# A change to a kernel

A Trainium2 kernel in raw Bass. Each change is traced through the code before it is run; then its result is given, and at the end why.

## The inputs

From the reference program:

~~~python
kernel_name = 'mk_decoder_postln_d1_seqx_r4_2d93b8'
~~~

The reference program's inputs, by name, type and shape:

~~~text
x: float32 [4, 1024, 256]
ctx_1024: float32 [4, 64, 256]
mask_1x1xSxS2_bk1: bool [1, 1, 1024, 64]
L0_attn_Wq: float32 [256, 256]
L0_attn_bq: float32 [256]
L0_attn_Wk: float32 [256, 256]
L0_attn_bk: float32 [256]
L0_attn_Wv: float32 [256, 256]
L0_attn_bv: float32 [256]
L0_attn_Wo: float32 [256, 256]
L0_attn_bo: float32 [256]
L0_xattn_w_q: float32 [256, 256]
L0_xattn_w_k: float32 [256, 256]
L0_xattn_w_v: float32 [256, 256]
L0_xattn_w_o: float32 [256, 256]
L0_ffn_w_gate: float32 [1024, 256]
L0_ffn_w_up: float32 [1024, 256]
L0_ffn_w_down: float32 [256, 1024]
~~~

## The kernel

This version passes the check below. Parts that the changes do not touch are left out, as marked.

~~~python
from contextlib import ExitStack
import concourse.bass as bass
from concourse import mybir
F32 = mybir.dt.float32
BF16 = mybir.dt.bfloat16
U8 = mybir.dt.uint8
ALU = mybir.AluOpType
ACT = mybir.ActivationFunctionType
AX = mybir.AxisListType
P = 128
BANK = 512
NBANK = 8
EPS = 1e-5
QMIN = 1e-5
QMAX = 127.0
ROUND = 1.5 * 2.0 ** 23
NEG = -1e30
OFF = -2.0 ** 100
Q_PART = [0, 0, 1, 1, 0, 2]
# ... lines 20 to 26 stand in the diff
        self.sem, self.setup, self.per = sem, setup, per
    def at(self, b, n):
        return n if b is None else b * self.per + (self.setup + n)
class Unit:
    def __init__(self, kind, idx, taker, nbank=1, beside=False):
        self.kind, self.idx, self.taker, self.nbank, self.beside = kind, idx, taker, nbank, beside
        self.maxima = []
class Plan:
    def __init__(self, units):
        pos, owner, self.count = 0, [None] * NBANK, {"act": 0, "dve": 0}
        self.beside = [u for u in units if u.beside]
        self.units, self.made = [u for u in units if not u.beside], 0
        self.find = {(u.kind, u.idx): u for u in units}
        for u in self.beside + self.units:
# ... lines 41 to 48 left out
            u.ready = self.made
# ... lines 50 to 56 left out
def decoder_layer(nc, x, ctx, mask, Wq, bq, Wk, bk, Wv, bv, Wo, bo, Xq, Xk, Xv, Xo, Wgate, Wup, Wdown, out):
    NB, T, C = x.shape
    TK = ctx.shape[1]
    H = 16
    D = C // H
    F = Wgate.shape[0]
    TB, CC, FC = T // P, C // P, F // P
# ... lines 64 to 66 left out
    QC = T // BANK
    TH = BANK // P
# ... lines 69 to 72 left out
    WCOUNT = 1.0 / (F * C)
    SLOTS = 4
    assert P % D == 0 and T % BANK == 0 and 2 * TK == P and SH % 32 == 0 and C == 2 * P
    pieces = [(t, e, h) for e in range(CC) for t in range(2) for h in range(QC)]
    NP = len(pieces)
    assert NP == CC * SLOTS
    def projected(beside):
        return ([Unit("xT", (c, h), "dve", beside=beside) for h in range(QC) for c in range(CC)]
# ... lines 81 to 89 left out
    def batch_units(following):
        units = projected(True) if following else []
        for h in range(QC):
            units += [Unit("yT", (c, h), "act") for c in range(CC)]
            units += [Unit("o", t, "dve") for t in range(h * TH, (h + 1) * TH)]
        v_units = [Unit("v", t, "dve") for t in range(TB)] if following else []
        def queries(h):
            return [Unit("x1T", (c, h), "act") for c in range(CC)] + [Unit("q2", (e, h), "act") for e in range(CC)]
        def maxima(h):
            return [Unit("max2", (t, e), "dve") for t in range(h * TH, (h + 1) * TH) for e in range(CC)]
        units += v_units[:TH] + queries(0) + v_units[TH:TH + 2] + maxima(0) + v_units[TH + 2:] + queries(1)
        units += [Unit("max2T", 0, "dve")]
        for p, m in zip(range(H // 2), maxima(1)):
            units += [Unit("score2", (p, 0), "act"), m]
        units += [Unit("max2T", 1, "dve")]
        pv2 = [(g, h) for h in range(QC) for g in range(NG)]
        for n, (g, h) in enumerate(pv2):
            units += [Unit("pv2", (g, h), "act")]
            units += [Unit("turn2", pv2[n - 1], "dve")] if n else []
            if (g, h) == (0, 1):
                units += [Unit("y2T", (c, 0), "act") for c in range(CC)] + [Unit("o2", t, "dve") for t in range(TH)]
            scores = {(0, 0): (0,), (1, 0): (1,), (2, 0): (2,), (3, 0): (3,), (0, 1): (4, 5), (1, 1): (6, 7)}
            units += [Unit("score2", (p, 1), "act") for p in scores.get((g, h), ())]
        units += [Unit("turn2", pv2[-1], "dve")]
        units += [Unit("y2T", (c, 1), "act") for c in range(CC)] + [Unit("o2", t, "dve") for t in range(TH, TB)]
        units += [Unit("xqT", (c, 0), "act") for c in range(CC)]
        for t in range(TB + LAG_D):
            if t == TH:
# ... lines 118 to 122 left out
            if t >= LAG_D:
                units += [Unit("down", t - LAG_D, "dve")]
# ... lines 125 to 130 left out
    for g in range(NG):
        for c in range(QC):
# ... lines 133 to 153 left out
    for u in whole.units:
        n = PACE_AT.get((u.kind, u.idx), PACE.get(u.kind, 0))
# ... lines 156 to 158 left out
    for g, c, kb, off, diag, first, last in steps:
        n = {0: 5, P: 3, 2 * P: 2, 3 * P: 2}[off]
        max_work.append(late[:n])
        late = late[n:]
    assert not late and not any(max_work[EARLY * SPG:])
    PRE_AT = [EARLY * SPG + 2 * n for n in range(len(whole.beside))]
    pre_work = [[whole.beside[PRE_AT.index(n)]] if n in PRE_AT else [] for n in range(NS)]
    x_v = x.rearrange("b (t p) c -> b p t c", p=P)
    out_v = out.rearrange("b (t p) c -> b p t c", p=P)
    scratch = nc.dram_tensor("parts_dram", [2, 3, C, T], BF16).ap()
    with ExitStack() as st:
        def sb(name, shape, dt=F32):
            return st.enter_context(nc.sbuf_tensor(name, shape, dt))
        wq, wk, wv, wo = (sb(f"w_{n}", [P, CC, C]) for n in "qkvo")
        xw = [sb(f"xw_{n}", [P, CC, C]) for n in "qkvo"]
# ... lines 174 to 180 stand in the diff
        maskT = sb("maskT", [TK, T], BF16)
        off_id = sb("off_id", [TK, HC, TK], BF16)
        pick = sb("pick", [H, H, TK], BF16)
        headmask = sb("headmask", [P, HC])
        half = sb("half", [P, TH])
        round_c, unround_c = sb("round_c", [P, 1]), sb("unround_c", [P, 1])
        wsum, wmean, wscale = sb("wsum", [P, 3]), sb("wmean", [P, 3]), sb("wscale", [P, 3])
        wdq = sb("wdq", [P, 3])
        xt = sb("xt", [P, TB, C])
        y = sb("y", [P, TB, C])
        xT = sb("xT", [P, CC, T])
        ctx_t = sb("ctx_t", [P, C])
# ... lines 193 to 196 left out
        q_stack, k_stack = sb("q_stack", [P, H, T], BF16), sb("k_stack", [P, H, T], BF16)
# ... lines 198 to 206 left out
        stats, mv = sb("stats", [P, TB, 6]), sb("mv", [P, TB, 2])
        veps, rstd = sb("veps", [P, TB]), sb("rstd", [P, TB])
# ... lines 209 to 213 left out
        CT = CC * T
        probs_f = probs[:].rearrange("p s h q -> p (s h q)")
        def view(at, n, dt=F32):
# ... lines 217 to 224 left out
        turned = region[:, CT:2 * CT].rearrange("p (c t) -> p c t", c=CC)
# ... lines 226 to 235 left out
        raw = [xt[:].rearrange("p t c -> p (t c)"), view(0, CT), view(4 * F, CT)]
        xraw = [view(2 * F + n * CC * C, CC * C) for n in range(4)]
# ... lines 238 to 240 left out
        ps = st.enter_context(nc.psum_tensor("ps", [P, NBANK, BANK], F32))
        def bank_h(k):
            return ps[:, k, :].bitcast(BF16)
        def sem(name, setup=0, per=0):
            return Signal(st.enter_context(nc.semaphore(name)), setup, per)
        kq_loaded = sem("kq_loaded")
        v_loaded = sem("v_loaded")
        xw_loaded = sem("xw_loaded")
        wo_loaded = sem("wo_loaded")
        ffn_loaded = sem("ffn_loaded")
        pool_ready = sem("pool_ready")
        consts_ready = sem("consts_ready")
        bias_scaled = sem("bias_scaled")
        mask_ready = sem("mask_ready")
        wsum_ready = sem("wsum_ready")
        wscale_ready = sem("wscale_ready")
# ... lines 257 to 262 stand in the diff
        act_taken = sem("act_taken", prologue.count["act"], whole.count["act"])
        dve_taken = sem("dve_taken", prologue.count["dve"], whole.count["dve"])
        high_ready = sem("high_ready", 0, NP)
        rest_ready = sem("rest_ready", 0, NP)
        mid_ready = sem("mid_ready", 0, NP)
        low_ready = sem("low_ready", 0, NP)
        part_stored = [sem(f"part_stored{n}", 0, 16 * NP // SLOTS) for n in range(SLOTS)]
        stack_loaded = [sem(f"stack_loaded{e}", 0, 16 * 2 * len(Q_PART)) for e in range(CC)]
        max_scores = sem("max_scores", 0, NM * NG)
        max_taken = sem("max_taken", 0, NM * NG)
        shift_ready = sem("shift_ready", 0, NG)
        shift_turned = sem("shift_turned", 0, NG)
        shift_loaded = sem("shift_loaded", 0, 16 * HG * NG)
        scores_ready = sem("scores_ready", 0, 2 * NS)
        probs_ready = sem("probs_ready", 0, 2 * NS)
        probs_masked = sem("probs_masked", 0, diag_count[-1])
        mask_begun = st.enter_context(nc.semaphore("mask_begun"))
        pv_done = sem("pv_done", 0, NS)
        o_copied = sem("o_copied", 0, NG * QC)
# ... lines 282 to 289 stand in the diff
        veps_ready = sem("veps_ready", 0, 3 * QC)
        rstd_ready = sem("rstd_ready", 0, 3 * QC)
        normed = sem("normed", 0, 3 * TB)
        dve_small = sem("dve_small", 0, 2 * QC + 2 * TB)
        x_scaled = sem("x_scaled", 0, QC)
        x_rounded = sem("x_rounded", 0, QC)
        dq_ready = sem("dq_ready", 0, QC)
        dq_d_ready = sem("dq_d_ready", 0, TB)
        xq_ready = sem("xq_ready", 0, QC)
        hid_scaled = sem("hid_scaled", 0, TB)
        hid_rounded = sem("hid_rounded", 0, TB)
        hq_ready = sem("hq_ready", 0, TB)
        stored = sem("stored", 16, 16)
        block = st.enter_context(nc.Block())
        @block.sync
        def _(sp):
            def store_parts(bt, e):
                for n, (t, e_n, h) in enumerate(pieces):
                    if e_n == e:
                        sp.wait_ge(low_ready.sem, low_ready.at(bt, n + 1))
                        sp.dma_start(scratch[t, :, e * P:(e + 1) * P, h * BANK:(h + 1) * BANK].rearrange("i p q -> p i q"),
                                     parts[n % SLOTS]).then_inc(part_stored[n % SLOTS].sem, 16)
            def load_stacks(b, bt, e):
                for m in range(SLOTS):
                    sp.wait_ge(part_stored[m].sem, part_stored[m].at(bt, 16 * (e + 1)))
                for t, (stack, order) in enumerate(((k_stack, K_PART), (q_stack, Q_PART))):
                    if b is not None and t == 1 and e == CC - 1:
                        sp.wait_ge(xq_ready.sem, xq_ready.at(b, QC))
                    for j, i in enumerate(order):
                        sp.dma_start(stack[j * D:(j + 1) * D, e * HC:(e + 1) * HC, :],
                                     scratch[t, i, e * P:(e + 1) * P, :].rearrange("(h d) n -> d h n", d=D)
                                     ).then_inc(stack_loaded[e].sem, 16)
            def load_shift(bt, g):
                sp.wait_ge(shift_turned.sem, shift_turned.at(bt, g + 1))
# ... lines 324 to 338 stand in the diff
            for r in range(2):
# ... lines 340 to 345 stand in the diff
                             src.rearrange("(c p) n -> p c n", p=P)).then_inc(ffn_loaded.sem, 16)
            for e in range(CC):
                store_parts(0, e)
# ... lines 349 to 358 stand in the diff
                    for e in range(CC):
# ... lines 360 to 367 stand in the diff
                    for g in range(EARLY):
                        load_shift(b + 1, g)
                sp.wait_ge(normed.sem, normed.at(b, 3 * TB))
                sp.dma_start(out_v[b], xt[:]).then_inc(stored.sem, 16)
            with sp.Fori(0, NB - 1) as b:
                batch(b, whole, True)
            batch(NB - 1, final, False)
            sp.wait_ge(stored.sem, (NB + 1) * stored.per)
        @block.gpsimd
        def _(pool):
            n_const = [0]
            def made(ins):
# ... lines 380 to 388 left out
            made(pool.memset(ones[:], 1.0))
# ... lines 390 to 394 left out
                                    pattern=[[0, HC], [-1, TK]], channel_multiplier=1))
            made(pool.memset(pick[:], 0.0))
            made(pool.affine_select(out=pick[:], in_=pick[:], compare_op=ALU.not_equal, fill=1.0, base=0,
                                    pattern=[[-1, H], [0, TK]], channel_multiplier=1))
            made(pool.memset(headmask[:], 1.0))
            made(pool.affine_select(out=headmask[:], in_=headmask[:], compare_op=ALU.is_ge, fill=0.0, base=0,
                                    pattern=[[-D, HC]], channel_multiplier=1))
            made(pool.affine_select(out=headmask[:], in_=headmask[:], compare_op=ALU.is_ge, fill=0.0, base=D - 1,
                                    pattern=[[D, HC]], channel_multiplier=-1))
            made(pool.memset(half[:], -0.5))
            made(pool.memset(k_stack[SH:SH + 1, :, :], 1.0))
            made(pool.memset(shift[:], -NEG))
# ... lines 407 to 419 stand in the diff
                        pool.sem_inc(mask_begun)
                        blk = probs[:, n % 3, :, 0:P]
                        pool.affine_select(out=blk, in_=blk, compare_op=ALU.is_ge, fill=0.0, base=0,
# ... lines 423 to 437 stand in the diff
        @block.tensor
        def _(pe):
            def turn(u, src):
                c, h = u.idx
                for i in range(TH):
                    mm = pe.transpose(ps[:, u.bank, i * P:(i + 1) * P], src[:, h * TH + i, c * P:(c + 1) * P], ident[:])
                return mm
            def project(k, w, src, e, h):
                for d in range(CC):
# ... lines 447 to 456 stand in the diff
                if u.free["act"]:
                    pe.wait_ge(act_taken.sem, act_taken.at(b, u.free["act"]))
# ... lines 459 to 465 stand in the diff
                    mm = turn(u, x_next)
                elif kind == "kq":
                    t, e, h = pieces[u.idx]
                    if b is None and u.idx == 0:
                        pe.wait_ge(kq_loaded.sem, 64)
                    pe.wait_ge(dve_taken.sem, dve_taken.at(b, find["xT", (CC - 1, h)].taken))
# ... lines 472 to 478 stand in the diff
                    for d in range(CC):
                        mm = pe.transpose(ps[:, k, d * P:(d + 1) * P], ctx_t[:, d * P:(d + 1) * P], ident[:])
                elif kind == "k2":
                    pe.wait_ge(act_taken.sem, act_taken.at(b, find["ctxT", 0].taken))
                    for d in range(CC):
                        mm = pe.matmul(ps[:, k, 0:TK], xw[1][:, d, u.idx * P:(u.idx + 1) * P], ctxT[:, d, 0:TK],
                                       start=(d == 0), stop=(d == CC - 1))
                elif kind == "v2":
                    for d in range(CC):
                        mm = pe.matmul(ps[:, k, 0:C], ctxT[:, d, :], xw[2][:, d, :],
                                       start=(d == 0), stop=(d == CC - 1))
                elif kind == "xwT":
                    pe.wait_ge(xw_loaded.sem, 80)
                    src = xraw[u.idx].rearrange("p (c n) -> p c n", c=CC)
                    for d in range(CC):
                        for e in range(CC):
                            at = d * C + e * P
                            mm = pe.transpose(ps[:, k, at:at + P], src[:, e, d * P:(d + 1) * P], ident[:])
# ... lines 497 to 501 left out
                elif kind == "wsum":
                    pe.wait_ge(wsum_ready.sem, 1)
                    mm = pe.matmul(ps[:, k, 0:3], ones[:], wsum[:], start=True, stop=True)
                elif kind == "wT":
                    n, d = u.idx
                    pe.wait_ge(tern_ready.sem, n + 1)
                    src = tern[n].rearrange("p (f d) -> p f d", f=FC)
                    for f in range(FC):
                        mm = pe.transpose(bank_h(k)[:, f * P:(f + 1) * P], src[:, f, d * P:(d + 1) * P], ident_h[:])
                elif kind == "wdT":
                    pe.wait_ge(tern_ready.sem, 3)
                    src = tern[2].rearrange("p (o f) -> p o f", o=CC)
                    for f in range(FC):
                        mm = pe.transpose(bank_h(k)[:, f * P:(f + 1) * P],
                                          src[:, u.idx, f * P:(f + 1) * P], ident_h[:])
                elif kind == "yT":
                    pe.wait_ge(y_ready.sem, y_ready.at(b, NG * QC))
# ... lines 519 to 525 stand in the diff
                elif kind == "q2":
                    pe.wait_ge(act_taken.sem, act_taken.at(b, find["x1T", (CC - 1, u.idx[1])].taken))
                    mm = project(k, xw[0], turned, *u.idx)
                elif kind == "max2":
                    t, e = u.idx
                    pe.wait_ge(act_taken.sem, act_taken.at(b, find["q2", (e, t // TH)].taken))
                    pe.matmul(ps[:, k, :], q2h[:, e, t * P:(t + 1) * P], k2h[:, e, :, :].rearrange("p h k -> p (h k)"),
                              start=True, stop=False)
                    mm = pe.matmul(ps[:, k, :], maskT[:, t * P:(t + 1) * P], off_id[:].rearrange("p h k -> p (h k)"),
                                   start=False, stop=True)
                elif kind == "max2T":
                    h = u.idx
                    pe.wait_ge(dve_taken.sem, dve_taken.at(b, find["max2", ((h + 1) * TH - 1, CC - 1)].taken))
                    for i in range(TH):
                        mm = pe.transpose(bank_h(k)[0:H, i * P:(i + 1) * P], shift2[:, h * TH + i, :], ident_h[:])
                elif kind == "score2":
                    p, h = u.idx
                    pe.wait_ge(dve_taken.sem, dve_taken.at(b, find["max2T", h].taken))
                    e, i = 2 * p // HC, 2 * p % HC
                    q = slice(h * BANK, (h + 1) * BANK)
# ... lines 546 to 551 left out
                elif kind == "pv2":
                    g, h = u.idx
                    pe.wait_ge(act_taken.sem, act_taken.at(b, find["score2", (2 * g + 1, h)].taken))
# ... lines 555 to 558 left out
                elif kind == "turn2":
                    n = pv2_order.index(u.idx)
                    pe.wait_ge(act_taken.sem, act_taken.at(b, find["pv2", u.idx].taken))
                    for i in range(TH):
                        mm = pe.transpose(ps[:, k, i * P:(i + 1) * P], o_sb[:, n % 2, i * P:(i + 1) * P], ident[:])
                elif kind == "y2T":
                    pe.wait_ge(dve_taken.sem, dve_taken.at(b, find["turn2", (NG - 1, u.idx[1])].taken))
                    mm = turn(u, y)
                elif kind == "o2":
                    pe.wait_ge(act_taken.sem, act_taken.at(b, find["y2T", (CC - 1, u.idx // TH)].taken))
                    mm = project_tokens(u, xw[3], turned)
                elif kind == "xqT":
                    c, h = u.idx
                    pe.wait_ge(xq_ready.sem, xq_ready.at(b, h + 1))
                    for i in range(TH):
                        mm = pe.transpose(bank_h(k)[:, i * P:(i + 1) * P], xq[:, h * TH + i, c * P:(c + 1) * P], ident_h[:])
                elif kind in ("gate", "up"):
                    pe.wait_ge(act_taken.sem, act_taken.at(b, find["xqT", (CC - 1, u.idx // TH)].taken))
# ... lines 577 to 585 left out
                elif kind == "down":
                    pe.wait_ge(act_taken.sem, act_taken.at(b, find["hT", u.idx].taken))
                    for f in range(FC):
                        mm = pe.matmul(ps[:, k, 0:C], hT[:, u.idx % 2, f, :], downT[:, f, :],
                                       start=(f == 0), stop=(f == FC - 1))
                mm.then_inc(unit_ready.sem, 1)
# ... lines 592 to 607 left out
            def scores(b, n, pair):
                g, c, kb, off, diag, first, last = steps[n]
# ... lines 610 to 617 left out
            def outputs(b, n):
                g, c, kb, off, diag, first, last = steps[n]
# ... lines 620 to 622 left out
                if first and g > 0:
                    pe.wait_ge(y_ready.sem, y_ready.at(b, (g - 1) * QC + c + 1))
                for i in range(HG):
                    mm = pe.matmul(ps[DV * i:DV * (i + 1), 4 + c, off:BANK], v_aug[:, kb, g * HG + i, :],
                                   probs[:, n % 3, i, 0:BANK - off], start=first, stop=last)
                mm.then_inc(pv_done.sem, 1)
            def attention(b, plan):
                pe.wait_ge(act_taken.sem, act_taken.at(b, 0))
                pe.wait_ge(dve_taken.sem, dve_taken.at(b, 0))
                for n in range(NS + 3):
# ... lines 633 to 649 left out
                    if n - 3 in ends:
# ... lines 651 to 653 left out
                        for i in range(TH):
                            mm = pe.transpose(ps[:, 4 + c, i * P:(i + 1) * P], o_sb[:, m % 2, i * P:(i + 1) * P], ident[:])
                        mm.then_inc(o_turned.sem, 1)
                    if plan.beside and n < NS:
                        for u in pre_work[n]:
                            if u is plan.beside[0]:
                                pe.wait_ge(max_taken.sem, max_taken.at(b, max_taken.per))
                            make(b, b + 1, plan, u)
            pe.wait_ge(pool_ready.sem, 2)
            for u in prologue.units:
                if u.kind == "xwT" and u.idx == 0:
                    pe.wait_ge(consts_ready.sem, 1)
                make(None, 0, prologue, u)
            pe.wait_ge(act_taken.sem, prologue.count["act"])
            pe.wait_ge(dve_taken.sem, prologue.count["dve"])
# ... lines 669 to 675 stand in the diff
                    make(b, b + 1, whole, u)
                    for g, i in u.maxima:
                        max_unit(b + 1, g, i)
            attention(NB - 1, final)
            for u in final.units:
                make(NB - 1, None, final, u)
        @block.scalar
        def _(act):
            def take(b, bt, plan, u):
                act.wait_ge(unit_ready.sem, unit_ready.at(b, u.ready))
                kind, k, find = u.kind, u.bank, plan.find
                if kind in ("yT", "x1T", "y2T"):
                    c, h = u.idx
                    ins = act.activation(turned[:, c, h * BANK:(h + 1) * BANK], ps[:, k, :], ACT.Copy)
# ... lines 690 to 701 left out
                elif kind == "q2":
# ... lines 703 to 706 left out
                    for dst in (q2h, q2T):
                        ins = act.activation(dst[:, e, h * BANK:(h + 1) * BANK], ps[:, k, :], ACT.Copy, scale=SCALE)
                elif kind == "score2":
                    p, h = u.idx
                    if h > 0:
                        act.wait_ge(unit_ready.sem, unit_ready.at(b, find["pv2", (p // 2, h - 1)].ready))
                    ins = act.activation(p2[:, p, :], ps[:, k, :], ACT.Exp)
                elif kind == "pv2":
                    n = pv2_order.index(u.idx)
                    if n >= 2:
                        act.wait_ge(unit_ready.sem, unit_ready.at(b, find["turn2", pv2_order[n - 2]].ready))
# ... lines 718 to 721 left out
                elif kind == "gate":
                    if u.idx >= 2:
                        act.wait_ge(dve_taken.sem, dve_taken.at(b, find["up", u.idx - 2].taken))
                    if u.idx % TH == 0:
                        act.wait_ge(dq_ready.sem, dq_ready.at(b, u.idx // TH + 1))
                    ins = act.activation(gated[:, u.idx % 2, :], ps[:, k:k + 2, :].rearrange("p n f -> p (n f)"),
                                         ACT.Silu, scale=dq_g[:, u.idx:u.idx + 1])
                elif kind == "hT":
                    if u.idx >= 2:
                        act.wait_ge(unit_ready.sem, unit_ready.at(b, find["down", u.idx - 2].ready))
# ... lines 732 to 737 left out
            def hidden_whole(b, plan, t):
                act.wait_ge(hid_rounded.sem, hid_rounded.at(b, t + 1))
                if t >= 2:
                    act.wait_ge(unit_ready.sem, unit_ready.at(b, plan.find["hT", t - 2].ready))
                act.activation(hq[:, t % 2, :], hid[:, t % 2, :], ACT.Identity, bias=unround_c[:, 0:1]
                               ).then_inc(hq_ready.sem, 1)
            def whole_tokens(b, h):
                act.wait_ge(x_scaled.sem, x_scaled.at(b, h + 1))
                for t in range(h * TH, (h + 1) * TH):
                    ins = act.activation(xqr[:, t, :], xt[:, t, :], ACT.Identity, bias=round_c[:, 0:1], scale=qs[:, t:t + 1])
                ins.then_inc(x_rounded.sem, 1)
                act.wait_ge(x_rounded.sem, x_rounded.at(b, h + 1))
                act.activation(xq[:, h * TH:(h + 1) * TH, :].rearrange("p t c -> p (t c)"),
                               xqr[:, h * TH:(h + 1) * TH, :].rearrange("p t c -> p (t c)"), ACT.Identity,
                               bias=unround_c[:, 0:1]).then_inc(xq_ready.sem, 1)
            def units(b, bt, plan):
                for u in plan.units:
                    if u.kind == "xqT" and u.idx[0] == 0:
                        whole_tokens(b, u.idx[1])
                    if u.taker == "act":
                        take(b, bt, plan, u)
                    if u.kind == "up" and u.idx >= 1:
                        round_hidden(b, u.idx - 1)
                        hidden_whole(b, plan, u.idx - 1)
                    if u.kind == "hT" and u.idx == TB - LAG_T:
                        round_hidden(b, TB - 1)
                        hidden_whole(b, plan, TB - 1)
            def attention(b):
                for n in range(NS + 2):
                    if n < NS:
                        g, c, kb, off, diag, first, last = steps[n]
# ... lines 769 to 783 left out
            with act.Fori(0, NB - 1) as b:
                attention(b)
                units(b, b + 1, whole)
            attention(NB - 1)
            units(NB - 1, None, final)
        @block.vector
        def _(dve):
            def high(b, bt, plan, n):
                if n >= SLOTS:
                    dve.wait_ge(part_stored[n % SLOTS].sem, part_stored[n % SLOTS].at(bt, 16 * (n // SLOTS)))
                dve.wait_ge(dve_taken.sem, dve_taken.at(b, plan.find["kq", n].taken))
                dve.tensor_copy(parts[n % SLOTS][:, 0, :], full[:, n % 2, :]).then_inc(high_ready.sem, 1)
            def rest(bt, n):
# ... lines 797 to 799 left out
                dve.tensor_tensor(rests[:, n % 2, :], full[:, n % 2, :], parts[n % SLOTS][:, 0, :], ALU.subtract
                                  ).then_inc(rest_ready.sem, 1)
            def middle_low(bt, n):
# ... lines 803 to 805 left out
                dve.tensor_tensor(parts[n % SLOTS][:, 2, :], rests[:, n % 2, :], parts[n % SLOTS][:, 1, :], ALU.subtract
                                  ).then_inc(low_ready.sem, 1)
            def prepare(b, bt, plan, u):
                take(b, bt, plan, u)
                if u.kind == "kq":
# ... lines 811 to 813 left out
                    high(b, bt, plan, n)
# ... lines 815 to 819 left out
            def normalise(b, m, src, g, c, ready):
                o = src.rearrange("p (n d) -> p n d", d=DV)
                dve.reciprocal(rden[:, m % 2, :], o[:, :, D]).then_inc(rden_ready.sem, 1)
                dve.wait_ge(rden_ready.sem, rden_ready.at(b, m + 1))
                dve.tensor_tensor(
                    y[:, c * TH:(c + 1) * TH, g * HG * D:(g + 1) * HG * D].rearrange("p i (h d) -> p i h d", d=D),
                    o[:, :, 0:D].rearrange("p (i h) d -> p i h d", h=HG),
                    rden[:, m % 2, :].rearrange("p (i h) -> p i h", h=HG).unsqueeze(3).broadcast_to([P, TH, HG, D]),
                    ALU.mult).then_inc(ready.sem, 1)
            def take(b, bt, plan, u):
                dve.wait_ge(unit_ready.sem, unit_ready.at(b, u.ready))
                kind, k, find = u.kind, u.bank, plan.find
# ... lines 832 to 834 left out
                elif kind == "kq":
# ... lines 836 to 842 left out
                    ins = dve.tensor_scalar(full[:, n % 2, :], ps[:, k, :], scale, bias[:, e:e + 1], ALU.mult, ALU.add)
                elif kind == "v":
                    ins = dve.tensor_tensor(v_aug[:, u.idx, :, 0:D], ps[:, k, 0:C].rearrange("p (h d) -> p h d", d=D),
                                            bv_b[:].rearrange("p (h d) -> p h d", d=D), ALU.add)
                elif kind == "k2":
                    for dst in (k2h, k2):
                        ins = dve.tensor_tensor(dst[:, u.idx, :, :], ps[:, k, 0:TK].unsqueeze(1).broadcast_to([P, HC, TK]),
                                                headmask[:].unsqueeze(2).broadcast_to([P, HC, TK]), ALU.mult)
                elif kind == "v2":
                    src = ps[:, k, 0:C].rearrange("p (n i d) -> p n i d", i=2, d=D)
                    dve.tensor_copy(v2[0:TK, :, 0, 0:D], src[0:TK, :, 0, :])
                    ins = dve.tensor_copy(v2[TK:P, :, 1, 0:D], src[TK:P, :, 1, :])
# ... lines 855 to 860 stand in the diff
                    ins = dve.tensor_reduce(shift2[:, t, e * HC:(e + 1) * HC],
                                            ps[:, k, :].rearrange("p (h k) -> p h k", k=TK), AX.X, ALU.max, negate=True)
                elif kind == "max2T":
                    ins = dve.tensor_copy(shift2T[0:H, u.idx * BANK:(u.idx + 1) * BANK], bank_h(k)[0:H, 0:BANK])
                elif kind == "turn2":
                    g, h = u.idx
                    normalise(b, NG * QC + pv2_order.index(u.idx), ps[:, k, :], g, h, dve_taken)
                    return
                elif kind == "up":
                    t = u.idx
                    dve.wait_ge(act_taken.sem, act_taken.at(b, find["gate", t].taken))
                    if t >= 2:
                        dve.wait_ge(hq_ready.sem, hq_ready.at(b, t - 1))
                    ins = dve.scalar_tensor_tensor(hid[:, t % 2, :], ps[:, k:k + 2, :].rearrange("p n f -> p (n f)"),
                                                   dq_u[:, t:t + 1], gated[:, t % 2, :], ALU.mult, ALU.mult)
                elif kind == "down":
                    t = u.idx
                    dve.wait_ge(dq_d_ready.sem, dq_d_ready.at(b, t + 1))
                    ins = dve.scalar_tensor_tensor(xt[:, t, :], ps[:, k, 0:C], dq_d[:, t:t + 1], xt[:, t, :],
                                                   ALU.mult, ALU.add)
                ins.then_inc(dve_taken.sem, 1)
            def norm_stats(b, i, h, summed):
                dve.wait_ge(dve_taken.sem, dve_taken.at(b, summed.taken))
                for t in range(h * TH, (h + 1) * TH):
                    ins = dve.bn_stats(stats[:, t, :], xt[:, t, :])
                ins.then_inc(stats_made.sem, 1)
                dve.wait_ge(stats_made.sem, stats_made.at(b, i * QC + h + 1))
                dve.sem_inc(aggregate_begun)
                for t in range(h * TH, (h + 1) * TH):
                    ins = dve.bn_aggr(mv[:, t, :], stats[:, t, :])
                ins.then_inc(stats_ready.sem, 1)
# ... lines 892 to 897 stand in the diff
                ins.then_inc(dve_small.sem, 1)
                dve.wait_ge(dve_small.sem, dve_small.at(b, small[0]))
            def quantise(b, h):
                half_t = slice(h * TH, (h + 1) * TH)
                dve.wait_ge(normed.sem, normed.at(b, TB + (h + 1) * TH))
                link(b, dve.tensor_reduce(amax[:, half_t], xt[:, half_t, :], AX.X, ALU.max, apply_absolute_value=True))
                link(b, dve.reciprocal(qs[:, half_t], amax[:, half_t]))
                dve.tensor_scalar(qs[:, half_t], qs[:, half_t], 1.0 / QMIN, QMAX, ALU.min, ALU.mult
                                  ).then_inc(x_scaled.sem, 1)
                dve.tensor_scalar(dq_g[:, half_t], amax[:, half_t], QMIN, wdq[:, 0:1], ALU.max, ALU.mult)
                dve.tensor_scalar(dq_u[:, half_t], amax[:, half_t], QMIN, wdq[:, 1:2], ALU.max, ALU.mult
                                  ).then_inc(dq_ready.sem, 1)
            def hidden_quantum(b, plan, t):
                dve.wait_ge(dve_taken.sem, dve_taken.at(b, plan.find["up", t].taken))
                link(b, dve.tensor_reduce(amax2[:, t:t + 1], hid[:, t % 2, :], AX.X, ALU.max, apply_absolute_value=True))
                link(b, dve.reciprocal(qs2[:, t:t + 1], amax2[:, t:t + 1]))
                dve.tensor_scalar(qs2[:, t:t + 1], qs2[:, t:t + 1], 1.0 / QMIN, QMAX, ALU.min, ALU.mult
                                  ).then_inc(hid_scaled.sem, 1)
                dve.tensor_scalar(dq_d[:, t:t + 1], amax2[:, t:t + 1], QMIN, wdq[:, 2:3], ALU.max, ALU.mult
# ... lines 917 to 924 left out
                if i == NM - 1:
                    dve.wait_ge(max_taken.sem, max_taken.at(b, n + 1))
                    dve.tensor_tensor(shift_h[:].rearrange("p (h t) -> p h t", t=TB), shift[:, g % 2, 0, :, :],
                                      shift[:, g % 2, 1, :, :], ALU.min).then_inc(shift_ready.sem, 1)
                    dve.wait_ge(shift_ready.sem, shift_ready.at(b, g + 1))
                    if g > 0:
                        dve.wait_ge(shift_loaded.sem, shift_loaded.at(b, 16 * HG * g))
                    dve.transpose(shiftT[:], shift_h[:]).then_inc(shift_turned.sem, 1)
            def attention(b, plan):
                for n in range(NS + 3):
                    for g, i in max_work[n] if n < NS else []:
                        take_max(b, g, i)
                    if n - 3 in ends:
# ... lines 938 to 945 stand in the diff
                            prepare(b, b + 1, plan, u)
            def units(b, bt, plan):
                small[0] = 0
# ... lines 949 to 955 stand in the diff
                    if u.kind == "wsum":
                        dve.wait_ge(ffn_loaded.sem, 48)
                        for n in range(3):
                            ins = dve.tensor_reduce(wsum[:, n:n + 1], raw[n], AX.X, ALU.add, apply_absolute_value=True)
                        ins.then_inc(wsum_ready.sem, 1)
                    if u.kind in ("xT", "kq"):
                        prepare(b, bt, plan, u)
                    elif u.taker == "dve":
                        take(b, bt, plan, u)
                    if u.kind == "wsum":
# ... lines 966 to 985 stand in the diff
                        take_max(bt, g, i)
            def ternary(u):
                dve.wait_ge(dve_taken.sem, u.taken)
                dve.tensor_scalar(wdq[:], wmean[:], 1.0 / QMAX, None, ALU.mult)
                dve.reciprocal(wscale[:], wmean[:]).then_inc(wscale_ready.sem, 1)
                dve.wait_ge(wscale_ready.sem, 1)
                for n in range(3):
                    ins = dve.tensor_scalar(raw[n], raw[n], wscale[:, n:n + 1], ROUND, ALU.mult, ALU.add)
                ins.then_inc(tern_step.sem, 1)
                dve.wait_ge(tern_step.sem, 1)
                for n in range(3):
                    ins = dve.tensor_scalar(raw[n], raw[n], -ROUND, 1.0, ALU.add, ALU.min)
                ins.then_inc(tern_step.sem, 1)
                dve.wait_ge(tern_step.sem, 2)
                for n in range(3):
                    if n == 2:
                        dve.wait_ge(tern_ready.sem, 2)
                    dve.tensor_scalar(tern[n], raw[n], -1.0, None, ALU.max).then_inc(tern_ready.sem, 1)
            dve.memset(v_aug[:, :, :, D:DV], 1.0)
            dve.wait_ge(kq_loaded.sem, 64)
            dve.tensor_scalar(bqs_c[:], bq_c[:], SCALE, None, ALU.mult).then_inc(bias_scaled.sem, 1)
            units(None, 0, prologue)
            for g in range(EARLY):
                for i in range(NM):
                    take_max(0, g, i, SETUP_MAX_BANKS)
# ... lines 1011 to 1018 stand in the diff
def kernel(**inputs):
    import numpy as np
    import concourse.bacc as bacc
    from concourse.bass_utils import run_bass_kernel_spmd
    nc = bacc.Bacc("TRN2", target_bir_lowering=False, num_devices=1)
    arrays, args = {}, []
    for name in _INS:
        a = np.ascontiguousarray(inputs[name])
        arrays[f"in_{name}"] = a
        args.append(nc.dram_tensor(f"in_{name}", a.shape, mybir.dt.from_np(a.dtype), kind="ExternalInput").ap())
    shape = inputs["x"].shape
    args.append(nc.dram_tensor("out_x", shape, F32, kind="ExternalOutput").ap())
# ... lines 1031 to 1033 left out
~~~

## The check

Each version is built for the chip and then run in the instruction-level simulator with its race detector on. The run must end, and the outputs must be finite and agree with the reference within bounds. A version can fail by a data race, a semaphore race, a deadlock, NaN or inf, wrong values, a read of memory that it has not written, or a refusal by the build. The simulator fills memory that was never written with NaN and refuses most reads of bytes that still belong to an earlier tile.

## Change 1, to the kernel above

~~~diff
--- before.py
+++ after.py
@@ -20,7 +20,7 @@
 K_PART = [0, 1, 0, 1, 2, 0]
 MAX_BANK = 6
 PACE = {"o": 1, "v": 1, "score2": 2, "pv2": 1, "turn2": 1, "o2": 1}
-PACE_AT = {("down", 5): 3, ("down", 6): 3, **{("score2", (p, 0)): 3 for p in range(8)}}
+PACE_AT = {("down", 5): 3, ("down", 7): 3, **{("score2", (p, 0)): 3 for p in range(8)}}
 SETUP_MAX_BANKS = 4
 class Signal:
     def __init__(self, sem, setup, per):
@@ -174,7 +174,7 @@
         gateT, upT = sb("gateT", [P, CC, F], BF16), sb("upT", [P, CC, F], BF16)
         downT = sb("downT", [P, FC, C], BF16)
         bq_c, bk_c, bqs_c = sb("bq_c", [P, CC]), sb("bk_c", [P, CC]), sb("bqs_c", [P, CC])
-        bv_b, bo_b = sb("bv_b", [P, C]), sb("bo_b", [P, C])
+        bv_b, bo_r = sb("bv_b", [P, C]), sb("bo_r", [1, C])
         ident, ident_h = sb("ident", [P, P]), sb("ident_h", [P, P], BF16)
         ones = sb("ones", [P, P])
         causal = sb("causal", [P, P], BF16)
@@ -257,6 +257,7 @@
         tern_step = sem("tern_step")
         tern_ready = sem("tern_ready")
         x_loaded = sem("x_loaded", 0, 16)
+        first_loaded = sem("first_loaded")
         res_loaded = sem("res_loaded", 0, 16)
         ctx_loaded = sem("ctx_loaded", 0, 32)
         unit_ready = sem("unit_ready", prologue.made, whole.made)
@@ -282,8 +283,6 @@
         o_turned = sem("o_turned", 0, NG * QC)
         rden_ready = sem("rden_ready", 0, 2 * NG * QC)
         y_ready = sem("y_ready", 0, NG * QC)
-        biased = sem("biased", 0, 1)
-        apply_begun = st.enter_context(nc.semaphore("apply_begun"))
         aggregate_begun = st.enter_context(nc.semaphore("aggregate_begun"))
         stats_made = sem("stats_made", 0, 3 * QC)
         stats_ready = sem("stats_ready", 0, 3 * QC)
@@ -324,15 +323,14 @@
                 row = q_stack[SH:SH + 1, g * HG:(g + 1) * HG, :].rearrange("o h (t i q) -> o i (h t) q", i=HG, q=P // HG)
                 for i in range(HG):
                     sp.dma_start(row[:, i], shiftT[i * 32:(i + 1) * 32, :]).then_inc(shift_loaded.sem, 16)
-            sp.dma_start(y[:], x_v[0]).then_inc(res_loaded.sem, 16)
+            sp.dma_start(y[:], x_v[0]).then_inc(first_loaded.sem, 16)
             for dst, src in ((wk, Wk), (wq, Wq)):
                 sp.dma_start(dst[:], src.rearrange("(c p) n -> p c n", p=P)).then_inc(kq_loaded.sem, 16)
             for dst, src in ((bq_c, bq), (bk_c, bk)):
                 sp.dma_start(dst[:], src.rearrange("(c p) -> p c", p=P),
                              allow_slow_non_contiguous=True).then_inc(kq_loaded.sem, 16)
             sp.dma_start(wv[:], Wv.rearrange("(c p) n -> p c n", p=P)).then_inc(v_loaded.sem, 16)
-            for dst, src in ((bv_b, bv), (bo_b, bo)):
-                sp.dma_start(dst[:], src.partition_broadcast(P)).then_inc(v_loaded.sem, 16)
+            sp.dma_start(bv_b[:], bv.partition_broadcast(P)).then_inc(v_loaded.sem, 16)
             for dst, src in zip(xraw, (Xq, Xk, Xv, Xo)):
                 sp.dma_start(dst.rearrange("p (c n) -> p c n", c=CC),
                              src.rearrange("(c p) n -> p c n", p=P)).then_inc(xw_loaded.sem, 16)
@@ -340,6 +338,7 @@
                 sp.dma_start(ctx_t[r * TK:(r + 1) * TK, :], ctx[0]).then_inc(ctx_loaded.sem, 16)
             sp.dma_start(mask_raw.rearrange("p (t k) -> p t k", k=TK),
                          mask[0, 0].rearrange("(t p) k -> p t k", p=P)).then_inc(xw_loaded.sem, 16)
+            sp.dma_start(bo_r[:], bo.rearrange("(o c) -> o c", o=1)).then_inc(wo_loaded.sem, 16)
             sp.dma_start(wo[:], Wo.rearrange("(c p) n -> p c n", p=P)).then_inc(wo_loaded.sem, 16)
             for dst, src in zip(raw, (Wgate, Wup, Wdown)):
                 sp.dma_start(dst.rearrange("p (c n) -> p c n", n=src.shape[1]),
@@ -349,10 +348,13 @@
                 load_stacks(None, 0, e)
             for g in range(EARLY):
                 load_shift(0, g)
+            sp.wait_ge(tern_ready.sem, 3)
             sp.sem_inc(stored.sem, stored.setup)
             def batch(b, plan, following):
                 if following:
                     sp.dma_start(x_next, x_v[b + 1]).then_inc(x_loaded.sem, 16)
+                sp.wait_ge(stored.sem, stored.at(b, 0))
+                sp.dma_start(xt[:], x_v[b]).then_inc(res_loaded.sem, 16)
                 for g in range(EARLY, NG):
                     load_shift(b, g)
                 if following:
@@ -360,8 +362,7 @@
                         store_parts(b + 1, e)
                         if e == 0:
                             load_stacks(b, b + 1, e)
-                    sp.wait_ge(unit_ready.sem, unit_ready.at(b, plan.find["y2T", (CC - 1, QC - 1)].ready))
-                    sp.dma_start(y[:], x_v[b + 1]).then_inc(res_loaded.sem, 16)
+                    sp.wait_ge(unit_ready.sem, unit_ready.at(b, plan.find["yT", (0, 0)].ready))
                     for r in range(2):
                         sp.dma_start(ctx_t[r * TK:(r + 1) * TK, :], ctx[b + 1]).then_inc(ctx_loaded.sem, 16)
                     load_stacks(b, b + 1, CC - 1)
@@ -407,13 +408,7 @@
             made(pool.memset(v2[:], 0.0))
             made(pool.memset(v2[0:TK, :, 0, D:DV], 1.0))
             pool.memset(v2[TK:P, :, 1, D:DV], 1.0).then_inc(consts_ready.sem, 1)
-            pool.wait_ge(v_loaded.sem, 48)
-            pool.wait_ge(tern_ready.sem, 3)
             def batch(b):
-                pool.wait_ge(res_loaded.sem, res_loaded.at(b, 16))
-                pool.wait_ge(stored.sem, stored.at(b, 0))
-                pool.tensor_tensor(xt[:], y[:], bo_b[:].unsqueeze(1).broadcast_to([P, TB, C]), ALU.add
-                                   ).then_inc(biased.sem, 1)
                 for n, (g, c, kb, off, diag, first, last) in enumerate(steps):
                     if diag:
                         pool.wait_ge(probs_ready.sem, probs_ready.at(b, 2 * n + 2))
@@ -423,15 +418,9 @@
                                            pattern=[[0, HG], [1, P]], channel_multiplier=-1
                                            ).then_inc(probs_masked.sem, 1)
                 for i in range(3 * QC):
-                    first = (i % QC) * TH
-                    half_t = slice(first, first + TH)
+                    half_t = slice((i % QC) * TH, (i % QC + 1) * TH)
                     pool.wait_ge(veps_ready.sem, veps_ready.at(b, i + 1))
                     pool.tensor_tensor(rstd[:, half_t], veps[:, half_t], half[:], ALU.pow).then_inc(rstd_ready.sem, 1)
-                    pool.wait_ge(rstd_ready.sem, rstd_ready.at(b, i + 1))
-                    pool.sem_inc(apply_begun)
-                    for t in range(first, first + TH):
-                        pool.tensor_scalar(xt[:, t, :], xt[:, t, :], mv[:, t, 0:1], rstd[:, t:t + 1],
-                                           ALU.subtract, ALU.mult).then_inc(normed.sem, 1)
             with pool.Fori(0, NB - 1) as b:
                 batch(b)
             batch(NB - 1)
@@ -447,10 +436,10 @@
                     mm = pe.matmul(ps[:, k, :], w[:, d, e * P:(e + 1) * P],
                                    src[:, d, h * BANK:(h + 1) * BANK], start=(d == 0), stop=(d == CC - 1))
                 return mm
-            def project_tokens(u, w, src):
+            def project_tokens(u, w, src, start=True):
                 for d in range(CC):
                     mm = pe.matmul(ps[:, u.bank, 0:C], src[:, d, u.idx * P:(u.idx + 1) * P], w[:, d, :],
-                                   start=(d == 0), stop=(d == CC - 1))
+                                   start=(start and d == 0), stop=(d == CC - 1))
                 return mm
             def make(b, bt, plan, u):
                 kind, k, find = u.kind, u.bank, plan.find
@@ -459,7 +448,7 @@
                 if u.free["dve"]:
                     pe.wait_ge(dve_taken.sem, dve_taken.at(b, u.free["dve"]))
                 if kind == "xT" and b is None:
-                    pe.wait_ge(res_loaded.sem, 16)
+                    pe.wait_ge(first_loaded.sem, 16)
                     mm = turn(u, y)
                 elif kind == "xT":
                     pe.wait_ge(x_loaded.sem, x_loaded.at(b, 16))
@@ -472,7 +461,7 @@
                     mm = project(k, (wk, wq)[t], xT, e, h)
                 elif kind == "v":
                     if b is None and u.idx == 0:
-                        pe.wait_ge(v_loaded.sem, 48)
+                        pe.wait_ge(v_loaded.sem, 32)
                     mm = project_tokens(u, wv, xT)
                 elif kind == "ctxT":
                     pe.wait_ge(ctx_loaded.sem, ctx_loaded.at(bt, 32))
@@ -519,7 +508,8 @@
                     mm = turn(u, y)
                 elif kind == "o":
                     pe.wait_ge(act_taken.sem, act_taken.at(b, find["yT", (CC - 1, u.idx // TH)].taken))
-                    mm = project_tokens(u, wo, turned)
+                    pe.matmul(ps[:, k, 0:C], ones[0:1, :], bo_r[:], start=True, stop=False)
+                    mm = project_tokens(u, wo, turned, start=False)
                 elif kind == "x1T":
                     pe.wait_ge(normed.sem, normed.at(b, (u.idx[1] + 1) * TH))
                     mm = turn(u, xt)
@@ -669,7 +659,7 @@
             for g in range(EARLY):
                 for i in range(NM):
                     max_unit(0, g, i, SETUP_MAX_BANKS)
-            pe.wait_ge(wo_loaded.sem, 16)
+            pe.wait_ge(wo_loaded.sem, 32)
             with pe.Fori(0, NB - 1) as b:
                 attention(b, whole)
                 for u in whole.units:
@@ -855,6 +845,8 @@
                 elif kind == "wsum":
                     ins = dve.tensor_scalar(wmean[:], ps[:, k, 0:3], WCOUNT, QMIN, ALU.mult, ALU.max)
                 elif kind in ("o", "o2"):
+                    if kind == "o" and u.idx == 0:
+                        dve.wait_ge(res_loaded.sem, res_loaded.at(b, 16))
                     ins = dve.tensor_tensor(xt[:, u.idx, :], ps[:, k, 0:C], xt[:, u.idx, :], ALU.add)
                 elif kind == "max2":
                     t, e = u.idx
@@ -892,6 +884,11 @@
                 dve.wait_ge(stats_ready.sem, stats_ready.at(b, i * QC + h + 1))
                 dve.tensor_scalar(veps[:, h * TH:(h + 1) * TH], mv[:, h * TH:(h + 1) * TH, 1], EPS, None, ALU.add
                                   ).then_inc(veps_ready.sem, 1)
+            def norm_apply(b, i, h):
+                dve.wait_ge(rstd_ready.sem, rstd_ready.at(b, i * QC + h + 1))
+                for t in range(h * TH, (h + 1) * TH):
+                    dve.tensor_scalar(xt[:, t, :], xt[:, t, :], mv[:, t, 0:1], rstd[:, t:t + 1],
+                                      ALU.subtract, ALU.mult).then_inc(normed.sem, 1)
             small = [0]
             def link(b, ins):
                 small[0] += 1
@@ -938,8 +935,6 @@
                         m = ends.index(n - 3)
                         g, c = steps[n - 3][0:2]
                         dve.wait_ge(o_turned.sem, o_turned.at(b, m + 1))
-                        if m == 0:
-                            dve.wait_ge(biased.sem, biased.at(b, 1))
                         normalise(b, m, ps[:, 4 + c, :], g, c, y_ready)
                     if plan.beside and n < NS:
                         for u in pre_work[n]:
@@ -949,7 +944,7 @@
                 for u in plan.units:
                     at = (u.kind, u.idx)
                     if u.kind == "v" and b is None and u.idx == 0:
-                        dve.wait_ge(v_loaded.sem, 48)
+                        dve.wait_ge(v_loaded.sem, 32)
                     if u.kind == "xwT" and u.idx == 0:
                         dve.wait_ge(xw_loaded.sem, 80)
                         dve.tensor_copy(mask_h, mask_raw).then_inc(mask_ready.sem, 1)
@@ -966,20 +961,29 @@
                         ternary(u)
                     if at == ("o", TH - 1):
                         norm_stats(b, 0, 0, u)
+                    if at == ("o", TH + 1):
+                        norm_apply(b, 0, 0)
                     if at == ("o", TB - 1):
                         norm_stats(b, 0, 1, u)
+                    if at == ("q2", (0, 0)):
+                        norm_apply(b, 0, 1)
                     if at == ("o2", TH - 1):
                         norm_stats(b, 1, 0, u)
                     if at == ("score2", (7, 1)):
+                        norm_apply(b, 1, 0)
                         quantise(b, 0)
                     if at == ("o2", TB - 1):
                         norm_stats(b, 1, 1, u)
                     if u.kind == "up":
                         hidden_quantum(b, plan, u.idx)
+                        if u.idx == 0:
+                            norm_apply(b, 1, 1)
                         if u.idx == 1:
                             quantise(b, 1)
                     if at == ("down", TH - 1):
                         norm_stats(b, 2, 0, u)
+                    if at == ("down", TH):
+                        norm_apply(b, 2, 0)
                     if at == ("down", TB - 1):
                         norm_stats(b, 2, 1, u)
                     for g, i in u.maxima:
@@ -1011,8 +1015,10 @@
             with dve.Fori(0, NB - 1) as b:
                 attention(b, whole)
                 units(b, b + 1, whole)
+                norm_apply(b, 2, 1)
             attention(NB - 1, final)
             units(NB - 1, None, final)
+            norm_apply(NB - 1, 2, 1)
 _INS = ["x", "ctx_1024", "mask_1x1xSxS2_bk1", "L0_attn_Wq", "L0_attn_bq", "L0_attn_Wk", "L0_attn_bk", "L0_attn_Wv",
         "L0_attn_bv", "L0_attn_Wo", "L0_attn_bo", "L0_xattn_w_q", "L0_xattn_w_k", "L0_xattn_w_v", "L0_xattn_w_o",
         "L0_ffn_w_gate", "L0_ffn_w_up", "L0_ffn_w_down"]
~~~

### Trace

1. Diff in order.
- `PACE_AT`: three max units move from `("down", 6)` to `("down", 7)`.
- `bo_b [P, C]` becomes `bo_r [1, C]`.
- New `first_loaded`; `biased` and `apply_begun` are removed.
- SP: the `y` load increments `first_loaded`; `v_loaded` loses one DMA, `wo_loaded` gains one. `tern_ready >= 3` is awaited before `stored` gets its 16. Each batch loads `xt` from `x_v[b]`; the load of `y` from `x_v[b + 1]` goes. The wait before `ctx_t` moves from `y2T` to `yT (0, 0)`.
- Pool: the bias add and the normalisation of `xt` go.
- PE: constants 32/32, a one-row bias matmul in `o`, a `start` parameter.
- DVE: a `res_loaded` wait at `o` 0, `norm_apply` at six places, the `biased` wait gone.

2. Pace. The number of slices is unchanged, 3 + 3. PE runs `max_unit` after each unit and DVE runs `take_max` from the same `u.maxima`, so both lists move together. The lines that fill `maxima` (156-158) and the rest of `max_unit` are left out. SP's `load_shift(b + 1, g)` precedes its `normed` wait; DVE performs `take_max` at `down` 7 and then the last `norm_apply`, with no wait on the store. No cycle arises.

3. DMA counts. `v_loaded` has `wv` and `bv_b`: 2 × 16 = 32, and PE and DVE both await 32. `wo_loaded` has `bo_r` and `wo`: 32, awaited once by PE before its loop. `first_loaded` has one DMA, awaited at 16. `kq_loaded` keeps four, 64. Each is a full count, which is what the Trainium skill's DMA page requires before data may be read.

4. `xt` load. Who used these bytes before? `raw[0]` is `xt`, holding `Wgate`. DVE rewrites it in `ternary` and reads it last for `tern[0]`; `tern_ready` reaches 3 after that, and SP awaits 3. `tern`'s placement is left out, but the removed pool write of `xt` had the same `tern_ready >= 3` condition, so the change adds no earlier write there. For b = 0, `stored.at(0, 0)` = 16, supplied by the `sem_inc`. For b = 1 it is 32, requiring the store of batch 0. For the last batch it is 16·NB. The output DMA has read `xt` before the overwrite, and it itself waited for `normed` 24(b+1), behind all DVE work on `xt`.

5. Reads of the new `xt`. The first reader is `take` of `o` 0: `dve.wait_ge(res_loaded.sem, res_loaded.at(b, 16))`, 16 for b = 0, 32 for b = 1. The next increment cannot come early, since its DMA waits for the store of the present batch. `o` 1 to 7 follow on the same queue. Closed there.

6. `y` without the `biased` wait. That wait protected pool's read of `y`, which no longer exists. The remaining early reader is PE's prologue `turn(u, y)`; its `unit_ready` is awaited by DVE in the prologue, before `normalise` with m = 0 writes. In later batches, `y2T` of half 1 is read by PE, then ACT, then `o2` on PE, and DVE takes `o2`; only then does the next attention write `y`. Ordered.

7. The bias matmul. `ones[0:1, :]` is K = 1, M = 128, F32, and `bo_r[:]` is K = 1, N = 256, F32, both at partition 0. The output is 256 columns of one bank. `start=True, stop=False`, then d = 0 with `start=(False and ...)` and d = 1 with `stop=True`. The PSUM page's rule is kept: the first matmul clears, the rest add. `ones` is filled by pool before `consts_ready` and was already used by PE in `wsum`. The result is y·Wo + bo on every row; adding `x` gives the former sum. `v` and `o2` keep the default start. The reader of PSUM waits for the last matmul's increment.

8. Normalisation counters. T = 1024 follows from the half structure (`QC` = 2, `TH` = 4, `TB` = 8). `norm_apply` waits for `i * QC + h + 1`: 1, 2, 3, 4, 5, 6; pool makes them in that order with halves 0, 1, 0, 1, 0, 1. `normed` rises 4, 8, ..., 24, agreeing with x1T (4, 8), quantise (12, 16) and store (24).

9. Does each apply come before its consumer? Stats 0/0 at `o` 3, apply at `o` 5, while x1T half 0 follows `o` 7. Apply 0/1 comes at `q2 (0, 0)`, which the DVE loop visits though ACT takes it; x1T half 1 stands later, and DVE waits for nothing of q2. Stats 1/0 at `o2` 3; `score2 (7, 1)` comes at pv2 (1, 1), after it, and apply precedes `quantise(0)`. Stats 1/1 at `o2` 7, apply at `up` 0, `quantise(1)` at `up` 1, before the xqT pair of half 1 at t = 4. Stats 2/0 at `down` 3, apply at `down` 4. Stats 2/1 at `down` 7, apply after `units`. Pool's only prerequisite is `veps_ready`, always issued earlier on DVE.

10. Same-engine hazards, since the VectorE page says a DRAIN does not make read-after-write safe. `mv` is awaited through `stats_ready`; `veps` reaches pool through `veps_ready`; `rstd` returns through `rstd_ready`. `xt` before apply was awaited by `summed.taken` and `stats_made`. `xt` after apply: `o2` hangs on the chain normed, x1T, q2, ..., y2T, o2; `down` follows quantise's `normed` wait. Could pool overwrite `rstd` half 0 while apply 0/0 reads it? Pool needs `veps_ready` 3, incremented by a DVE instruction behind apply, with waits between. The next `bn_aggr` over `mv` likewise stands behind o2 takes. The added loop lacks a `sem_inc` after its wait; DVE is strict FIFO, so later iterations cannot pass the first.

11. The earlier SP wait. `ctx_t` for b + 1 may be overwritten once `ctxT` for b has read it. That happened in batch b - 1 or the prologue, before `yT (0, 0)` on PE. But `load_stacks(b, b + 1, CC - 1)` now also comes earlier. It writes heads 8-15 of `k_stack`; the readers are attention's score and max matmuls, all before yT on PE, and matmuls complete in order. The unit maxima read for b + 1 only. The `q_stack` half keeps its own `xq_ready` wait, which protects the temporaries there. Whether any view lies over `k_stack` is in lines left out; nothing printed shows one.

12. Space is unchanged, given the reservation for `[1, C]`. No removed name (`bo_b`, `biased`, `apply_begun`) survives in printed code.

13. Weighing: no fault was found. The riskiest new access is the `xt` DMA, closed by `sp.wait_ge(stored.sem, stored.at(b, 0))` with the preceding `tern_ready` wait; second is the earlier `k_stack` load, dependent on unprinted aliases. The forecast is that the version should pass.

Verdict before the run: it passes the check (chance of passing: 83 in 100).

### Result

The version passed the check.

## Why change 1 passed

A near version failed with a data race:

~~~text
RaceCondition: Single-core race (core 0)
WRITE(k_stack) without proper synchronization with prior op READ(k_stack) which is PE instruction #882, but this WRITE is only synchronized with PE instructions through #881. The current op is SDMA packets on HWDGE queue of SP (qSPDynamicHW) engines 0,1,2,3,4,5,6,7,8,9,10,11,12,13,14,15 (#91 on engine 0).
Prior Instruction I-2470 :  PE Matmult wait:S[probs_ready]>=R[PE_tmp_2467] out=[dt.float32@ps_set:[[4096, 128], [1, 128]]] in=[dt.bfloat16@q_stack_set+13184:[[16384, 97], [1, 128]], dt.bfloat16@k_stack_set+13184:[[16384, 97], [1, 128]]] start_tensor_calc=True stop_tensor_calc=True tile_size=(128, 128) tile_position=(0, 0) 
[cut]
~~~

From that version to this one:

~~~diff
--- before.py
+++ after.py
@@ -363,4 +363,5 @@
                         if e == 0:
                             load_stacks(b, b + 1, e)
+                    sp.wait_ge(unit_ready.sem, unit_ready.at(b, plan.find["yT", (0, 0)].ready))
                     for r in range(2):
                         sp.dma_start(ctx_t[r * TK:(r + 1) * TK, :], ctx[b + 1]).then_inc(ctx_loaded.sem, 16)
~~~

The easiest place to break was the early `load_stacks(b, b + 1, CC - 1)`. Its `k_stack` DMAs write heads 8 to 15 and otherwise wait only for `part_stored`; the `xq_ready` wait applies to `t == 1`, the `q_stack` half. `part_stored` descends from the beside units that PE interleaves with attention, so it does not cover the last score matmuls.

The near version lacks only `sp.wait_ge(unit_ready.sem, unit_ready.at(b, plan.find["yT", (0, 0)].ready))`. Its message reports a write of `k_stack` against a read by PE instruction #882, the write being ordered only through #881. The read starts at element 13184 = 12 × 1024 + 896 with row 16384 = 16 × 1024: head 12, key block 7, inside the range just named. It lies in the score path, since it waits on `probs_ready` and reads `q_stack` too.

In this version SP waits for yT (0, 0), which PE makes after `attention(b, whole)`. The tensor engine page of the Trainium skill says matmuls start and complete in program order, so that unit's increment covers every attention read of `k_stack`. The deciding rule is from code and skill page: a DMA overwrite must be ordered after the last reader, for example by a wait on that reader, on a compute instruction that the same in-order engine issues after it, or on something that itself waited for one of these.

The new `xt` load is likewise held by the `stored` and `tern_ready` waits.

On a chip. No chip run of this version is shown, and a pass in the simulator leaves that open.

The trace in hindsight. The forecast was right. Step 11 decided it: it saw that the moved wait also advances the last stack load, and closed it with PE's completion order; the near run confirms that the wait is needed. Step 11 rested on left-out lines for views that might lie over `k_stack`; step 4 for where `tern` lies; step 2 for how `maxima` are filled; step 9 for the place of the second xqT pair. The pass settles these doubts for the simulator only.

To carry over. When a wait in front of several DMAs is moved earlier or dropped, list every buffer that the DMAs behind it overwrite, and check that what is left standing orders each overwrite after its last reader, for example by a wait on that reader, on a compute instruction that the same in-order engine issues after it, or on something that itself waited for one of these.
